# GpSimd residual step: the spacer ahead of the accumulating DMA, and a small scratch tensor for it

A Trainium2 kernel in raw Bass, reviewed for correctness before it was run.

## The reference

~~~python
import numpy as np
import jax
import jax.numpy as jnp
def _softmax(x, axis=-1):
    return jax.nn.softmax(x, axis=axis)
def _gelu(x):
    return jax.nn.gelu(x, approximate=True)
def _silu(x):
    return jax.nn.silu(x)
def _sigmoid(x):
    return jax.nn.sigmoid(x)
def _layernorm(x, axis=-1, eps=1e-05):
    m = jnp.mean(x, axis=axis, keepdims=True)
    v = jnp.var(x, axis=axis, keepdims=True)
    return (x - m) / jnp.sqrt(v + eps)
def _scatter_add(tgt, idx, src, axis=0):
    return tgt.at[idx].add(src)
def _segment_sum(src, seg, n):
    return jax.ops.segment_sum(src, seg, n)
kernel_name = 'mk_metaformer_d1_conv_nchw256_r2_1e14a9'
def setup_inputs(seed: int=0):
    np.random.seed(seed)
    _w = jnp.asarray
    def _rec_inputs():
        import jax
        import jax.numpy as jnp
        _gk = jax.random.key(seed)
        x = -0.0002091 + 1 * jax.random.normal(jax.random.fold_in(_gk, 1), (32, 128, 56, 56), jnp.float32)
        return x
    x = _rec_inputs()
    def _L0_conv_setup():
        import jax, jax.numpy as jnp
        import numpy as np
        EPS = 1e-05
        @jax.custom_vjp
        def sign_a(x):
            return jnp.sign(x)
        def _sign_a_fwd(x):
            return (jnp.sign(x), x)
        def _sign_a_bwd(x, g):
            return (g * (jnp.abs(x) <= 1.0).astype(g.dtype),)
        sign_a.defvjp(_sign_a_fwd, _sign_a_bwd)
        @jax.custom_vjp
        def sign_w(x):
            return jnp.sign(x)
        def _sign_w_fwd(x):
            return (jnp.sign(x), None)
        def _sign_w_bwd(_, g):
            return (g,)
        sign_w.defvjp(_sign_w_fwd, _sign_w_bwd)
        def quant_weight_W2(w):
            wc = jnp.clip(w - jnp.mean(w, axis=1, keepdims=True), -1.0, 1.0)
            alpha = jnp.mean(jnp.abs(wc), axis=(1, 2, 3), keepdims=True)
            return sign_w(wc) * alpha
        key = jax.random.key(seed)
        kx, kw, kb, kg, kbt = jax.random.split(key, 5)
        x = jax.random.normal(kx, (32, 128, 56, 56), jnp.float32)
        w = jax.random.normal(kw, (128, 128, 3, 3), jnp.float32) * 0.05
        b = jax.random.normal(kb, (128,), jnp.float32) * 0.01
        gamma = 1.0 + 0.1 * jax.random.normal(kg, (128,), jnp.float32)
        beta = 0.1 * jax.random.normal(kbt, (128,), jnp.float32)
        return {'x': x, 'w': w, 'b': b, 'gamma': gamma, 'beta': beta}
    _L0_conv_all = _L0_conv_setup()
    _L0_conv_in = {k: v for k, v in _L0_conv_all.items() if k in ('w', 'b', 'gamma', 'beta')}
    del _L0_conv_all
    def _L0_ffn_setup():
        import jax, jax.numpy as jnp
        import numpy as np
        B, S, D = (8, 2048, 128)
        H = 4 * D
        CAPACITY = 0.5
        key = jax.random.key(seed)
        ks = jax.random.split(key, 6)
        x = jax.random.normal(ks[0], (B, S, D), dtype=jnp.float32)
        attention_mask = jnp.zeros((B, 1, 1, S), dtype=jnp.float32)
        wr = jax.random.normal(ks[1], (D, 1), dtype=jnp.float32) * 0.02
        br = jnp.zeros((1,), dtype=jnp.float32)
        w1 = jax.random.normal(ks[2], (D, H), dtype=jnp.float32) * 0.02
        b1 = jnp.zeros((H,), dtype=jnp.float32)
        w2 = jax.random.normal(ks[3], (H, D), dtype=jnp.float32) * 0.02
        b2 = jnp.zeros((D,), dtype=jnp.float32)
        return {'x': x, 'attention_mask': attention_mask, 'wr': wr, 'br': br, 'w1': w1, 'b1': b1, 'w2': w2, 'b2': b2}
    _L0_ffn_all = _L0_ffn_setup()
    _L0_ffn_in = {k: v for k, v in _L0_ffn_all.items() if k in ('attention_mask', 'wr', 'br', 'w1', 'b1', 'w2', 'b2')}
    del _L0_ffn_all
    return {'x': x, 'L0_conv_w': _L0_conv_in['w'], 'L0_conv_b': _L0_conv_in['b'], 'L0_conv_gamma': _L0_conv_in['gamma'], 'L0_conv_beta': _L0_conv_in['beta'], 'L0_ffn_attention_mask': _L0_ffn_in['attention_mask'], 'L0_ffn_wr': _L0_ffn_in['wr'], 'L0_ffn_br': _L0_ffn_in['br'], 'L0_ffn_w1': _L0_ffn_in['w1'], 'L0_ffn_b1': _L0_ffn_in['b1'], 'L0_ffn_w2': _L0_ffn_in['w2'], 'L0_ffn_b2': _L0_ffn_in['b2']}
def reference(x, L0_conv_w, L0_conv_b, L0_conv_gamma, L0_conv_beta, L0_ffn_attention_mask, L0_ffn_wr, L0_ffn_br, L0_ffn_w1, L0_ffn_b1, L0_ffn_w2, L0_ffn_b2):
    import jax
    import jax.numpy as jnp
    def _L0_conv_ref(x, w, b, gamma, beta):
        import jax, jax.numpy as jnp
        import numpy as np
        EPS = 1e-05
        @jax.custom_vjp
        def sign_a(x):
            return jnp.sign(x)
        def _sign_a_fwd(x):
            return (jnp.sign(x), x)
        def _sign_a_bwd(x, g):
            return (g * (jnp.abs(x) <= 1.0).astype(g.dtype),)
        sign_a.defvjp(_sign_a_fwd, _sign_a_bwd)
        @jax.custom_vjp
        def sign_w(x):
            return jnp.sign(x)
        def _sign_w_fwd(x):
            return (jnp.sign(x), None)
        def _sign_w_bwd(_, g):
            return (g,)
        sign_w.defvjp(_sign_w_fwd, _sign_w_bwd)
        def quant_weight_W2(w):
            wc = jnp.clip(w - jnp.mean(w, axis=1, keepdims=True), -1.0, 1.0)
            alpha = jnp.mean(jnp.abs(wc), axis=(1, 2, 3), keepdims=True)
            return sign_w(wc) * alpha
        xa = sign_a(x)
        wq = quant_weight_W2(w)
        y = jax.lax.conv_general_dilated(xa, wq, window_strides=(1, 1), padding=[(1, 1), (1, 1)], dimension_numbers=('NCHW', 'OIHW', 'NCHW'))
        y = y + b[None, :, None, None]
        mean = jnp.mean(y, axis=(0, 2, 3), keepdims=True)
        var = jnp.var(y, axis=(0, 2, 3), keepdims=True)
        y = (y - mean) * jax.lax.rsqrt(var + EPS)
        y = y * gamma[None, :, None, None] + beta[None, :, None, None]
        return jax.nn.relu(y)
    def _L0_ffn_ref(x, attention_mask, wr, br, w1, b1, w2, b2):
        import jax, jax.numpy as jnp
        import numpy as np
        B, S, D = (8, 2048, 128)
        H = 4 * D
        CAPACITY = 0.5
        b, s, d = x.shape
        weights = (jnp.einsum('bsd,do->bso', x, wr) + br)[..., 0]
        k = max(1, int(CAPACITY * s))
        kk = k - 1 if k > 1 else 1
        _, idx = jax.lax.top_k(weights, k)
        sel_idx = idx[:, :kk]
        sel = jnp.take_along_axis(x, sel_idx[:, :, None], axis=1)
        h = jax.nn.gelu(jnp.einsum('bkd,dh->bkh', sel, w1) + b1)
        y = jnp.einsum('bkh,hd->bkd', h, w2) + b2
        w_sel = jnp.take_along_axis(weights, sel_idx, axis=1)
        y = y * w_sel[..., None]
        batch_idx = jnp.arange(b)[:, None]
        processed = jnp.zeros_like(x).at[batch_idx, sel_idx].set(y)
        return processed + x
    def _gn(v, G=32, eps=1e-05):
        B_, C_, H_, W_ = v.shape
        g = v.reshape(B_, G, C_ // G, H_, W_)
        m = jnp.mean(g, axis=(2, 3, 4), keepdims=True)
        s = jnp.var(g, axis=(2, 3, 4), keepdims=True)
        return ((g - m) / jnp.sqrt(s + eps)).reshape(v.shape)
    def _ln_c(v, eps=1e-06):
        m = jnp.mean(v, axis=1, keepdims=True)
        s = jnp.var(v, axis=1, keepdims=True)
        return (v - m) / jnp.sqrt(s + eps)
    def _ln_t(v, eps=1e-05):
        m = jnp.mean(v, axis=-1, keepdims=True)
        s = jnp.var(v, axis=-1, keepdims=True)
        return (v - m) / jnp.sqrt(s + eps)
    def _to_tokens(v):
        B_, C_, H_, W_ = v.shape
        return v.reshape(B_, C_, H_ * W_).transpose(0, 2, 1)
    def _from_tokens(t, like):
        B_, C_, H_, W_ = like.shape
        return t.transpose(0, 2, 1).reshape(B_, C_, H_, W_)
    x = x + _L0_conv_ref(_ln_c(x), L0_conv_w, L0_conv_b, L0_conv_gamma, L0_conv_beta)
    t = _to_tokens(x)
    t = t + _L0_ffn_ref(_ln_t(t), L0_ffn_attention_mask, L0_ffn_wr, L0_ffn_br, L0_ffn_w1, L0_ffn_b1, L0_ffn_w2, L0_ffn_b2)
    x = _from_tokens(t, x)
    return x
_drawn_inputs = setup_inputs
def setup_inputs(seed=0):
    import zlib
    import numpy as np
    out = dict(_drawn_inputs(seed))
    spreads = {'L0_ffn_b1': (0.0, 0.8), 'L0_ffn_b2': (0.0, 0.8)}
    factors = {'L0_conv_b': 8.0, 'L0_ffn_wr': 8.0, 'L0_ffn_w1': 8.0, 'L0_ffn_w2': 8.0}
    for name, (base, spread) in spreads.items():
        noise = np.random.default_rng([zlib.crc32(name.encode()), seed]).standard_normal(out[name].shape)
        drawn = base * np.exp(spread * noise) if base else spread * noise
        out[name] = jnp.asarray(drawn.astype(out[name].dtype))
    for name, factor in factors.items():
        out[name] = (out[name] * factor).astype(out[name].dtype)
    return out
~~~

## The kernel before

This version passed the check below.

Parts that the change does not touch are left out, as marked.

~~~python
import numpy as np
import concourse.bass as bass
from concourse import mybir
from contextlib import ExitStack
C = 128
SIDE = 56
TOK = SIDE * SIDE
ROWS = 8
T = ROWS * SIDE
NCH = TOK // T
TAPS = 9
PAD = SIDE + 2
TILE = 112
NT = TOK // TILE
TPG = T // TILE
HID = 512
NB = HID // C
TOP = max(1, int(0.5 * TOK)) - 1
HALF = (NCH + 1) // 2
CAND = 16
SUB = C // CAND
SLEN = TOK // SUB
ROUNDS = 8
MR_ROWS, MR_COLS = 98, 32
EPS = 1e-5
PIECES = 3
T_SCALE = 1024.0
W_TOP = 2.0 ** 14
K_ID, K_CEN, K_STRI, K_TRIU, K_ONES, K_CAND, K_CIDX, K_MHALF, K_END = (
    0, 128, 256, 384, 416, 544, 560, 561, 561 + NT)
def constants():
    t = np.zeros((C, K_END), np.float32)
    p, q = np.arange(C)[:, None], np.arange(C)[None, :]
    t[:, K_ID:K_ID + C] = p == q
    t[:, K_CEN:K_CEN + C] = (p == q) - 1.0 / C
    t[:, K_CAND:K_CAND + CAND - 1] = p % CAND == q[:, 1:CAND]
    t[:, K_STRI:K_STRI + C] = p < q
    t[:, K_TRIU:K_TRIU + MR_COLS] = p <= q[:, :MR_COLS]
    t[:, K_ONES:K_ONES + C] = 1.0
    t[:, K_CIDX] = np.arange(C) % CAND
    t[:, K_MHALF:K_END] = -0.5
    return t
POS = 2 * NB * NCH
RELU_AT = [9, 14, 18, 22, 37, 39, 45]
TRANSPOSE_AT = [1, 3, 4, 5, 9, 10, 11]
VAR_AT = 14
STAT_AT = 23
NORM_AT = [31, 39, 47, 54, 63, 71, 76]
BASE_AT = [34, 42, 52, 58, 65, 73, 79]
ROUTER_AT = [15, 16, 17, 20, 21, 23, 27]
COUNT_AT = [35, 39, 42, 46, 50, 53, 58, 61]
MASK_AT = 66
SCAN_AT = 69
OUT_AT = [19, 24, 29, 33, 38, 45, 52]
def block_kernel(nc, consts, x_in, cw_in, cb_in, gamma_in, beta_in, wr_in, br_in, w1_in, b1_in,
                 w2_in, b2_in, out, n_img):
    f32, f32r = mybir.dt.float32, mybir.dt.float32r
    bf16, f16, i32 = mybir.dt.bfloat16, mybir.dt.float16, mybir.dt.int32
    ALU = mybir.AluOpType
    ACT = mybir.ActivationFunctionType
    AX = mybir.AxisListType
    x_v = x_in.rearrange("b c h w -> (b c) (h w)")
    out_v = out.rearrange("b c h w -> (b c) (h w)")
    y_dram = nc.dram_tensor("y_int", [n_img * C, TOK], f16).ap()
    w_dram = nc.dram_tensor("w_row", [n_img, TOK], f32).ap()
    with ExitStack() as ctx:
        def sb(name, shape, dt):
            return ctx.enter_context(nc.sbuf_tensor(name, shape, dt))
        def sem(name):
            return ctx.enter_context(nc.semaphore(name))
        kt = sb("kt", [C, K_END], f32)
        ident = kt[:, K_ID:K_ID + C]
        centre_r = sb("centre_r", [C, C], f32r)
        ones_b = sb("ones_b", [C, C], bf16)
        cwT = sb("cwT", [C, TAPS, C], bf16)
        w1_h = sb("w1_h", [C, HID], f16)
        w1_l = sb("w1_l", [C, HID], f16)
        w1_s = sb("w1_s", [C, HID], f32)
        w2_c = sb("w2_c", [C, NB, C], f32)
        b1c = sb("b1c", [C, NB], f32)
        cols = sb("cols", [C, 8], f32)
        cb_c, gamma_c, beta_c, b2_c, wr_c, br_c = (cols[:, i:i + 1] for i in range(6))
        wsel_h = sb("wsel_h", [C, 2 * C], f16)
        wsel_l = sb("wsel_l", [C, 2 * C], f16)
        wr_s = sb("wr_s", [C, 1], f32)
        norms = sb("norms", [C, 2], f32)
        roots = sb("roots", [C, 2], f32)
        up = sb("up", [C, 2], f32)
        undo = sb("undo", [C, 2], f32)
        sm = sb("sm", [C, 32], f32)
        (bound, abs_sum, bn_ve, bn_r, mean_y, bias_d) = (sm[:, i:i + 1] for i in range(6))
        half = sm[:, 6:8]
        squares = sm[:, 8:10]
        wmean = sm[:, 16:16 + TAPS]
        bn_mv = sm[:, 26:28]
        ident_b = sb("ident_b", [C, C], bf16)
        steps = sb("steps", [C, ROUNDS], f32)
        candc = sb("candc", [C, ROUNDS], f32)
        neg_b = sb("neg_b", [C, 1], f32)
        cand0 = sb("cand0", [C, 1], f32)
        alpha = sb("alpha", [C, 1], f32)
        bn_s = sb("bn_s", [C, 1], f32)
        bn_t = sb("bn_t", [C, 1], f32)
        xb = [sb(f"xb{b}", [C, TOK], f32) for b in range(2)]
        y16 = [sb(f"y16{b}", [C, TOK], f16) for b in range(2)]
        base = [sb(f"base{b}", [C, TOK], f32) for b in range(2)]
        yo = [sb(f"yo{b}", [C, TOK], f32) for b in range(2)]
        th = sb("th", [C, TOK], f16)
        tl = sb("tl", [C, TOK], f16)
        sg = [yo[b][:, 0:PAD * PAD // 2].bitcast(bf16).rearrange("p (r w) -> p r w", w=PAD) for b in range(2)]
        bnst = base[0][:, 0:n_img * NCH * 6].rearrange("p (g s) -> p g s", s=6)
        xh = [sb(f"xh{b}", [C, T], f32r) for b in range(2)]
        xl = [sb(f"xl{b}", [C, T], f32r) for b in range(2)]
        zr = [sb(f"zr{b}", [C, T], f32) for b in range(2)]
        ur = [sb(f"ur{b}", [C, T], f32) for b in range(2)]
        tr = [sb(f"tr{b}", [C, T], f32) for b in range(2)]
        hs = [sb(f"hs{b}", [C, NB, T], f32) for b in range(2)]
        cw, cwc = (o[:, TOK - C * TAPS:TOK] for o in yo)
        cwa = base[1][:, 0:C * TAPS]
        cws = base[1][:, C * TAPS:C * TAPS * 3 // 2].bitcast(bf16).rearrange("o (t i) -> o t i", i=C)
        w1_f = base[1][:, 2 * C * TAPS:2 * C * TAPS + HID]
        rows = sb("rows", [C, TOK], bf16)
        st = sb("st", [TILE, NT, 6], f32)
        stw = sb("stw", [TILE, 6, NT], f32)
        rm = sb("rm", [TILE, 2, NT], f32)
        rms = sb("rms", [NT, PIECES, 2, TILE], bf16)
        rrest = sb("rrest", [NT, 2, TILE], f32)
        wrow = sb("wrow", [NCH, T], f32)
        wse = sb("wse", [C, SLEN], f32)
        junk = sb("junk", [C, SLEN], bf16)
        wk = sb("wk", [MR_ROWS, MR_COLS], f32)
        mk = sb("mk", [MR_ROWS, 8, MR_COLS], f32)
        mks = sb("mks", [MR_ROWS, PIECES, MR_COLS], bf16)
        grest = sb("grest", [MR_ROWS, MR_COLS], f32)
        et = sb("et", [MR_COLS, MR_ROWS], f32)
        srch = sb("srch", [C, 8], f32)
        lo_c, cand_c, rowg_c, rowe_c, off_c, idx_c = (srch[:, i:i + 1] for i in range(6))
        cnt_c = sb("cnt_c", [C, 1], f16)
        cand_sel = sb("cand_sel", [C, CAND - 1], f16)
        reached = sb("reached", [C, CAND - 1], f32)
        ps = ctx.enter_context(nc.psum_tensor("ps", [C, 8, 512], f32))
        H_BANK, Y_BANK, T_BANK, BC0, BC1 = 0, 4, 5, 6, 7
        CEN_BANK, CONV_BANK = 0, 2
        ties_sb = mk[:, 2, :]
        cnt_ps = ps[:, T_BANK, 0:CAND - 1]
        off_ps = ps[0:MR_ROWS, T_BANK, T:T + 1]
        cw_loaded = sem("cw_loaded")
        kt_loaded = sem("kt_loaded")
        x0_begun = sem("x0_begun")
        params_in = sem("params_in")
        prep = sem("prep")
        prep_pool = sem("prep_pool")
        squares_ready = sem("squares_ready")
        squares_summed = sem("squares_summed")
        bound_ready = sem("bound_ready")
        bound_rooted = sem("bound_rooted")
        cw_centred = sem("cw_centred")
        abs_summed = sem("abs_summed")
        cw_signed = sem("cw_signed")
        cw_transposed = sem("cw_transposed")
        tables_ready = sem("tables_ready")
        var_bn_ready = sem("var_bn_ready")
        bn_rooted = sem("bn_rooted")
        cw_ready = sem("cw_ready")
        border_clear = sem("border_clear")
        x_in_s = [sem(f"x_in{b}") for b in range(2)]
        xh_ready = sem("xh_ready")
        split_ready = sem("split_ready")
        centred = sem("centred")
        signed = sem("signed")
        conv_done = sem("conv_done")
        y_copied = sem("y_copied")
        bn_taken = sem("bn_taken")
        y_saved = [sem(f"y_saved{b}") for b in range(2)]
        coef_ready = sem("coef_ready")
        xy_in = [[sem(f"xy_in{b}_{part}") for part in range(2)] for b in range(2)]
        relu_ready = sem("relu_ready")
        x1_ready = [sem(f"x1_ready{i}") for i in range(2)]
        transposed = sem("transposed")
        stats_taken = sem("stats_taken")
        stat_step = sem("stat_step")
        var_ready = sem("var_ready")
        rstd_ready = sem("rstd_ready")
        mr_ready = sem("mr_ready")
        stat_rows = sem("stat_rows")
        rms_h = sem("rms_h")
        rms_ready = sem("rms_ready")
        norm_rows_in = sem("norm_rows_in")
        bc_stats = sem("bc_stats")
        u_ready = sem("u_ready")
        t_ready = sem("t_ready")
        base_ready = sem("base_ready")
        th_ready = sem("th_ready")
        tl_ready = sem("tl_ready")
        w_done = sem("w_done")
        w_taken = sem("w_taken")
        w_saved = sem("w_saved")
        w_search_in = sem("w_search_in")
        w_mask_in = sem("w_mask_in")
        part_counts = sem("part_counts")
        counts_summed = sem("counts_summed")
        search_step = sem("search_step")
        mask_step = sem("mask_step")
        ties_ready = sem("ties_ready")
        ties_t = sem("ties_t")
        ties_copied = sem("ties_copied")
        ties_scanned = sem("ties_scanned")
        gate_ready = sem("gate_ready")
        gate_rows_in = sem("gate_rows_in")
        bc_gate = sem("bc_gate")
        h_done = sem("h_done")
        h_ready = sem("h_ready")
        y_done = sem("y_done")
        y_taken = sem("y_taken")
        gated = sem("gated")
        out_ready = sem("out_ready")
# ... lines 217 to 225 left out
                body(n, n % 2)
            turns = (last - first) // 2
            with eng.Fori(0, turns) as k:
                body(k * 2 + first, first % 2)
                body(k * 2 + (first + 1), (first + 1) % 2)
            for n in range(first + 2 * turns, hi):
                body(n, n % 2)
        def is_int(n):
            return isinstance(n, int)
        def has(n, low=0, high=n_img):
            return not is_int(n) or low <= n < high
        def cut(t, c, size=T):
            return t[:, c * size:(c + 1) * size]
        LOW_PART_AT = [p + 1 for p in NORM_AT]
        def due(table, shift, n, b, pos):
            steps = [table] if is_int(table) else table
            found = []
            for at, m, mb in ((pos, n + shift, (b + shift) % 2), (pos + POS, n + shift - 1, (b + shift + 1) % 2)):
                if at in steps and has(m):
                    found.append((m, mb, steps.index(at)))
            return found
        def done(table, shift, n, pos):
            steps = [table] if is_int(table) else table
            if is_int(n):
                return sum((m - shift) * POS + p < n * POS + pos for m in range(n_img) for p in steps)
            return (n + shift) * len(steps) + (sum(p < pos for p in steps) - sum(p - POS >= pos for p in steps))
        MASK_STEPS = 9
        PART = (slice(0, HALF * T), slice(HALF * T, TOK))
        P1 = (1, n_img - 1)
        P2 = (3, n_img - 3)
        block = ctx.enter_context(nc.Block())
        @block.sync
        def _(sp):
            sp.dma_start(cw, cw_in.rearrange("o i h w -> o (i h w)")).then_inc(cw_loaded, 16)
            sp.dma_start(xb[0][:, 0:HALF * T], x_v[0:C, 0:HALF * T]).then_inc(x0_begun, 16)
            sp.dma_start(xb[0][:, HALF * T:TOK], x_v[0:C, HALF * T:TOK]).then_inc(x_in_s[0], 16)
            sp.dma_start(xb[1][:, :], x_v[C:2 * C, :]).then_inc(x_in_s[1], 16)
            sp.dma_start(w1_f, w1_in).then_inc(params_in, 16)
            sp.dma_start(w2_c[:, :, :], w2_in.rearrange("(n p) d -> p n d", p=C)).then_inc(params_in, 16)
            for i, p in enumerate((cb_in, gamma_in, beta_in, b2_in)):
                sp.dma_start(cols[:, i:i + 1], p.rearrange("(c a) -> c a", a=1)).then_inc(params_in, 16)
            sp.dma_start(wr_c, wr_in).then_inc(params_in, 16)
            sp.dma_start(br_c, br_in.rearrange("(a n) -> a n", a=1).to_broadcast([C, 1])).then_inc(params_in, 16)
            for j in range(NB):
                sp.dma_start(b1c[:, j:j + 1], b1_in[j * C:(j + 1) * C].rearrange("(c a) -> c a", a=1)
                             ).then_inc(params_in, 16)
            def load_x(n, b, part):
                sp.dma_start(xb[b][:, PART[part]], x_v[bass.ds(n * C, C), PART[part]]).then_inc(xy_in[b][part], 16)
            def load_y(n, b, part):
                sp.dma_start(y16[b][:, PART[part]], y_dram[bass.ds(n * C, C), PART[part]]
                             ).then_inc(xy_in[b][part], 16)
            def phase1(n, b):
                sp.wait_ge(split_ready, (n + 1) * NCH)
                if has(n + 2):
                    sp.dma_start(xb[b][:, :], x_v[bass.ds((n + 2) * C, C), :]).then_inc(x_in_s[b], 16)
                else:
                    for part in range(2):
                        load_x(n + 2 - n_img, b, part)
                sp.wait_ge(y_copied, (n + 1) * NCH)
                sp.dma_start(y_dram[bass.ds(n * C, C), :], y16[b][:, :]).then_inc(y_saved[b], 16)
            pairs(sp, phase1, 1, n_img - 2, 0, n_img)
            for b in range(2):
                sp.wait_ge(y_saved[b], 16 * (n_img // 2))
                sp.wait_ge(bn_taken, (n_img - 1 + b) * NCH)
                for part in range(2):
                    load_y(b, b, part)
            def store(n, b, part):
                sp.wait_ge(out_ready, n * NCH + (HALF, NCH)[part])
                sp.dma_start(out_v[bass.ds(n * C, C), PART[part]], yo[b][:, PART[part]]).then_inc(out_saved[b], 16)
            def phase2(n, b):
                if has(n + 2, 2):
                    sp.wait_ge(base_ready, n * NCH + HALF)
                    load_x(n + 2, b, 0)
                    load_y(n + 2, b, 0)
                if has(n - 1):
                    sp.wait_ge(gate_ready, n)
                    for s in range(PIECES):
                        sp.dma_start(rows[64 + s:65 + s, :].rearrange("a (r t) -> a r t", t=MR_COLS),
                                     mks[:, s, :]).then_inc(gate_rows_in, 16)
                if has(n + 1):
                    sp.wait_ge(rms_ready, n + 2)
                    for q in range(2):
                        for s in range(PIECES):
                            sp.dma_start(rows[32 * q + s:32 * q + s + 1, :].rearrange("a (j p) -> a j p", p=TILE),
                                         rms[:, s, q, :]).then_inc(norm_rows_in, 16)
                if has(n):
                    sp.wait_ge(w_taken, n + 1)
                    sp.dma_start(w_dram[bass.ds(n, 1), :].rearrange("a (c t) -> (a c) t", t=T),
                                 wrow[:, :]).then_inc(w_saved, 16)
                    sp.wait_ge(w_saved, (n + 1) * 16)
                    w_n = w_dram[bass.ds(n, 1), :]
                    sp.dma_start(wse[:, :], w_n.rearrange("a (s t) -> s a t", s=SUB).to_broadcast([SUB, CAND, SLEN])
                                 ).then_inc(w_search_in, 16)
                    sp.dma_start(wk[:, :], w_n.rearrange("a (r t) -> (a r) t", t=MR_COLS)).then_inc(w_mask_in, 16)
                if has(n + 2, 2):
                    sp.wait_ge(base_ready, (n + 1) * NCH)
                    load_x(n + 2, b, 1)
                    load_y(n + 2, b, 1)
                if has(n - 1):
                    store(n - 1, 1 - b, 0)
                    store(n - 1, 1 - b, 1)
            pairs(sp, phase2, *P2, -2, n_img + 1)
            for b in range(2):
                sp.wait_ge(out_saved[b], 32 * (n_img // 2))
        @block.gpsimd
        def _(pool):
            for b in range(2):
                nc.gpsimd.memset(sg[b], 0.0).then_inc(border_clear, 1)
            nc.gpsimd.memset(wsel_h[:, :], 0.0).then_inc(prep_pool, 1)
            nc.gpsimd.memset(wsel_l[:, :], 0.0).then_inc(prep_pool, 1)
            pool.wait_ge(bound_ready, 1)
            nc.gpsimd.tensor_tensor(roots[:, :], norms[:, :], half, ALU.pow).then_inc(bound_rooted, 1)
            pool.wait_ge(var_bn_ready, 1)
            nc.gpsimd.tensor_tensor(bn_r, bn_ve, kt[:, K_MHALF:K_MHALF + 1], ALU.pow).then_inc(bn_rooted, 1)
            def residual(n, b, c):
                pool.wait_ge(prep_pool, 2)
                pool.wait_ge(relu_ready, n * NCH + c + 1)
                nc.gpsimd.dma_start(cut(xb[b], c), zr[(b + c) % 2][:, :],
                                    accum_op=ALU.add).then_inc(x1_ready[(b + c) % 2], 16)
            def low_part(n, b, c):
                pool.wait_ge(th_ready, n * NCH + c + 1)
                nc.gpsimd.tensor_tensor(cut(tl, c), tr[(b + c) % 2][:, :], cut(th, c),
                                        ALU.subtract).then_inc(tl_ready, 1)
            def add_base(m, b, c):
                g = m * NCH + c
                pool.wait_ge(gated, g + 1)
                pool.wait_ge(base_ready, g + 1)
                nc.gpsimd.tensor_tensor(cut(yo[b], c), cut(yo[b], c), cut(base[b], c),
                                        ALU.add).then_inc(out_ready, 1)
            def phase2(n, b):
                for pos in range(POS):
                    for m, mb, _ in due(VAR_AT + 1, 1, n, b, pos):
                        pool.wait_ge(var_ready, m + 1)
                        nc.gpsimd.tensor_tensor(rm[:, 0, :], stw[:, 5, :], kt[0:TILE, K_MHALF:K_END],
                                                ALU.pow).then_inc(rstd_ready, 1)
                    for m, mb, c in due(RELU_AT, 2, n, b, pos):
                        residual(m, mb, c)
                    for m, mb, c in due(LOW_PART_AT, 1, n, b, pos):
                        if has(m - 1):
                            pool.wait_ge(h_done, ((m - 1) * NCH + c + 1) * NB)
                            pool.wait_ge(w_done, m)
                        low_part(m, mb, c)
                    for m, mb, c in due([p + 1 for p in OUT_AT], -1, n, b, pos):
                        add_base(m, mb, c)
            pairs(pool, phase2, *P2, -2, n_img + 1)
        @block.scalar
        def _(act):
            act.dma_start(kt[:, :], consts).then_inc(kt_loaded, 16)
            act.wait_ge(cw_centred, 1)
            nc.scalar.activation(cwa, cwc, ACT.Abs, accum_out=abs_sum).then_inc(abs_summed, 1)
            nc.scalar.activation(cws, cwc.rearrange("o (i t) -> o t i", t=TAPS),
                                 ACT.Sign).then_inc(cw_signed, 1)
            for t in range(TAPS):
                act.wait_ge(cw_transposed, t + 1)
                nc.scalar.activation(cwT[:, t, :], ps[:, t % 2, 0:C // 2].bitcast(bf16),
                                     ACT.Copy).then_inc(cw_ready, 1)
            def sign(n, b, c):
                g = n * NCH + c
                act.wait_ge(centred, g + 1)
                if c == 0:
                    if has(n - 2):
                        act.wait_ge(conv_done, (n - 1) * NCH)
                    if is_int(n) and n < 2:
                        act.wait_ge(border_clear, n + 1)
                bank = CEN_BANK + (b + c) % 2
                nc.scalar.activation(sg[b][:, 1 + c * ROWS:1 + (c + 1) * ROWS, 1:1 + SIDE],
                                     ps[:, bank, 0:T].rearrange("p (r w) -> p r w", w=SIDE),
                                     ACT.Sign).then_inc(signed, 1)
            for c in range(NCH):
                sign(0, 0, c)
            def phase1(n, b):
                for c in range(NCH):
                    act.wait_ge(conv_done, n * NCH + c + 1)
                    if c == 0 and has(n - 2):
                        act.wait_ge(y_saved[b], (n - b) * 8)
                        act.wait_ge(bn_taken, (n - 1) * NCH)
                    nc.scalar.activation(cut(y16[b], c), ps[:, CONV_BANK + (b + c) % 2, 0:T],
                                         ACT.Copy).then_inc(y_copied, 1)
                    if has(n + 1):
                        sign(n + 1, 1 - b, c)
            pairs(act, phase1, 3, n_img - 1, 0, n_img)
            act.wait_ge(coef_ready, 2)
            def phase2(n, b):
                for pos in range(POS):
                    slot, j = divmod(pos, 2 * NB)
                    if j < NB and has(n):
                        g = n * NCH + slot
                        act.wait_ge(h_done, g * NB + j + 1)
                        if j == 0:
                            wait_count(act, y_done, g - 1)
                        nc.scalar.activation(hs[(b + slot) % 2][:, j, :], ps[:, H_BANK + j, 0:T],
                                             ACT.Gelu_apprx_tanh, bias=b1c[:, j:j + 1],
                                             scale=undo[:, 1:2]).then_inc(h_ready, 1)
                    if j == 2 * NB - 1 and (has(n) and slot > 0 or slot == 0 and has(n - 1)):
                        c = (slot - 1) % NCH
                        m, mb = (n, b) if slot > 0 else (n - 1, 1 - b)
                        act.wait_ge(y_done, m * NCH + c + 1)
                        if c == 0 and has(m - 2):
                            act.wait_ge(out_saved[mb], (m - mb) * 16)
                        nc.scalar.activation(cut(yo[mb], c), ps[:, Y_BANK, 0:T], ACT.Identity,
                                             bias=b2_c).then_inc(y_taken, 1)
                    for m, mb, c in due(RELU_AT, 2, n, b, pos):
                        if c in (0, HALF):
                            act.wait_ge(xy_in[mb][c // HALF], (m - mb) * 16 + 32)
                        await_x1(act, m, mb, c - 2)
                        nc.scalar.activation(zr[(mb + c) % 2][:, :], cut(y16[mb], c), ACT.Relu,
                                             bias=bn_t[:, :], scale=bn_s[:, :]).then_inc(relu_ready, 1)
                    for m, mb, c in due(LOW_PART_AT, 1, n, b, pos):
                        if has(m - 1):
                            act.wait_ge(h_done, ((m - 1) * NCH + c + 1) * NB)
                            act.wait_ge(w_done, m)
                        act.wait_ge(t_ready, m * NCH + c + 1)
                        nc.scalar.activation(cut(th, c), tr[(mb + c) % 2][:, :], ACT.Copy).then_inc(th_ready, 1)
            pairs(act, phase2, *P2, -2, n_img + 1)
        @block.vector
        def _(dve):
            done = [0]
            def link(ins):
                done[0] += 1
                ins.then_inc(prep, 1)
                dve.wait_ge(prep, done[0])
            V = nc.vector
            dve.wait_ge(kt_loaded, 16)
            V.tensor_copy(ident_b[:, :], ident).then_inc(tables_ready, 1)
            V.tensor_copy(centre_r[:, :], kt[:, K_CEN:K_CEN + C]).then_inc(tables_ready, 1)
            def split(n, b, c):
                g = n * NCH + c
                if is_int(n) and n == 0:
                    if c in (0, HALF):
                        dve.wait_ge(x_in_s[0] if c else x0_begun, 16)
                elif c == 0:
                    dve.wait_ge(x_in_s[b], (n - b) * 8 + 16)
                wait_count(dve, centred, g - 1)
# ... lines 459 to 463 left out
            dve.wait_ge(cw_loaded, 16)
            link(V.tensor_reduce(wmean, cw.rearrange("o (i t) -> o t i", t=TAPS), AX.X, ALU.add))
            link(V.tensor_scalar(wmean, wmean, 1.0 / C, None, ALU.mult))
            cw3 = cw.rearrange("o (i t) -> o i t", t=TAPS)
# ... lines 468 to 489 left out
            dve.wait_ge(params_in, 16 * N_PARAMS)
            V.tensor_copy(cand_sel[:, :], kt[:, K_CAND:K_CAND + CAND - 1])
            V.tensor_copy(ones_b[:, :], kt[:, K_ONES:K_ONES + C])
            V.memset(half, 0.5)
            V.tensor_tensor(squares[:, 0:1], wr_c, wr_c, ALU.mult)
            link(V.tensor_tensor(w1_s[:, :], w1_f, w1_f, ALU.mult))
            V.tensor_reduce(squares[:, 1:2], w1_s[:, :], AX.X, ALU.add).then_inc(squares_ready, 1)
            phase1(1, 1)
            dve.wait_ge(squares_summed, 1)
            link(V.tensor_scalar(norms[:, :], ps[:, BC0, 0:2], float(C), 1e-30, ALU.mult, ALU.add))
            V.tensor_scalar(norms[:, 1:2], norms[:, 1:2], 1.0 / C, None, ALU.mult).then_inc(bound_ready, 1)
            phase1(2, 0)
# ... lines 502 to 508 left out
            link(V.tensor_scalar(wr_s[:, :], wr_c, up[:, 0:1], None, ALU.mult))
            dve.wait_ge(prep_pool, 2)
            V.tensor_copy(w1_h[:, :], w1_s[:, :])
            link(V.tensor_copy(wsel_h[:, C:C + 1], wr_s[:, :]))
            V.tensor_tensor(w1_l[:, :], w1_s[:, :], w1_h[:, :], ALU.subtract)
            link(V.tensor_tensor(wsel_l[:, C:C + 1], wr_s[:, :], wsel_h[:, C:C + 1], ALU.subtract))
            link(V.scalar_tensor_tensor(lo_c, br_c, -1.0, br_c, ALU.mult, ALU.max))
            link(V.tensor_tensor(bound, roots[:, 0:1], lo_c, ALU.add))
            link(V.tensor_scalar(bound.bitcast(i32), bound.bitcast(i32), 0x7F800000, None, ALU.bitwise_and))
            link(V.tensor_scalar(neg_b[:, :], bound, -2.0, None, ALU.mult))
            for r in range(ROUNDS):
                last = V.tensor_scalar(steps[:, r:r + 1], neg_b[:, :], -2.0 / CAND ** (r + 1), None, ALU.mult)
            link(last)
            link(V.tensor_scalar(candc[:, :], steps[:, :], kt[:, K_CIDX:K_CIDX + 1], None, ALU.mult))
            link(V.tensor_tensor(cand0[:, :], neg_b[:, :], candc[:, 0:1], ALU.add))
            pairs(dve, phase1, 3, n_img - 1, 3, n_img)
            batch_stats(n_img - 1, (n_img - 1) % 2, NCH - 1)
# ... lines 526 to 528 left out
            link(V.tensor_scalar(alpha[:, :], abs_sum, 1.0 / (C * TAPS), None, ALU.mult))
            link(V.scalar_tensor_tensor(mean_y, bn_mv[:, 0:1], alpha[:, :], cb_c, ALU.mult, ALU.add))
            link(V.tensor_scalar(bn_ve, bn_mv[:, 1:2], alpha[:, :], alpha[:, :], ALU.mult, ALU.mult))
            V.tensor_scalar(bn_ve, bn_ve, EPS, None, ALU.add).then_inc(var_bn_ready, 1)
            link(V.tensor_tensor(bias_d, cb_c, mean_y, ALU.subtract))
            dve.wait_ge(bn_rooted, 1)
            link(V.tensor_tensor(bn_r, bn_r, gamma_c, ALU.mult))
            V.tensor_tensor(bn_s[:, :], bn_r, alpha[:, :], ALU.mult).then_inc(coef_ready, 1)
            V.scalar_tensor_tensor(bn_t[:, :], bias_d, bn_r, beta_c, ALU.mult, ALU.add).then_inc(coef_ready, 1)
            def tile_stats(m, c):
                dve.wait_ge(transposed, m * NCH + c + 1)
# ... lines 540 to 542 left out
            STAT_STEPS = 6
# ... lines 544 to 547 left out
            def token_variance(m):
                dve.wait_ge(stats_taken, (m + 1) * NCH)
                V.tensor_tensor(mean2, st[:, :, 1], st[:, :, 4], ALU.add)
                link_stat(V.tensor_tensor(dif, st[:, :, 1], st[:, :, 4], ALU.subtract), m, 1)
                V.tensor_tensor(m2sum, st[:, :, 2], st[:, :, 5], ALU.add)
                link_stat(V.tensor_tensor(sq, dif, dif, ALU.mult), m, 2)
                link_stat(V.scalar_tensor_tensor(var_c, sq, C / 4.0, m2sum, ALU.mult, ALU.add), m, 3)
                V.tensor_scalar(ve_c, var_c, 1.0 / C / T_SCALE ** 2, EPS / T_SCALE ** 2, ALU.mult,
                                ALU.add).then_inc(var_ready, 1)
            def mean_over_std(m):
                dve.wait_ge(rstd_ready, m + 1)
# ... lines 559 to 579 left out
            def token_base(m, b, c):
# ... lines 581 to 585 left out
                V.scalar_tensor_tensor(cut(base[b], c), tr[ring][:, :], 1.0 / T_SCALE, cut(xb[b], c), ALU.mult,
                                       ALU.add).then_inc(base_ready, 1)
            def take_router(n):
                dve.wait_ge(w_done, n + 1)
                if has(n - 1):
                    dve.wait_ge(w_saved, n * 16)
                V.tensor_scalar(wrow[:, :], ps[0:NCH, T_BANK, 0:T], undo[0:NCH, 0:1], br_c[0:NCH, :],
                                ALU.mult, ALU.add).then_inc(w_taken, 1)
            SEARCH_STEPS = 3 * ROUNDS - 1
            def count_above(n, r):
# ... lines 596 to 599 left out
                with nc.allow_low_precision(reason="integers up to SLEN"):
                    V.tensor_scalar(junk[:, :], wse[:, :], cand0[:, :] if r == 0 else cand_c, None, ALU.is_ge,
                                    ALU.add, accum_out=cnt_c[:, :]).then_inc(part_counts, 1)
            def choose(n, r):
                dve.wait_ge(counts_summed, n * ROUNDS + r + 1)
                V.tensor_scalar(reached[:, :], cnt_ps, float(TOP), None, ALU.is_ge, ALU.add,
                                accum_out=idx_c).then_inc(search_step, 1)
            def raise_end(n, r):
                dve.wait_ge(search_step, n * SEARCH_STEPS + 3 * r + 1)
                V.tensor_scalar(lo_c, idx_c, steps[:, r:r + 1], neg_b[:, :] if r == 0 else lo_c,
                                ALU.mult, ALU.add).then_inc(search_step, 1)
            def next_candidate(n, r):
                dve.wait_ge(search_step, n * SEARCH_STEPS + 3 * r + 2)
                if r + 1 < ROUNDS:
                    V.tensor_scalar(cand_c, lo_c, candc[:, r + 1:r + 2], None, ALU.add).then_inc(search_step, 1)
            above, at_least, ties, keep, chosen, gate = (mk[:, i, :] for i in range(6))
            R = slice(0, MR_ROWS)
# ... lines 617 to 619 left out
            def find_ties(n):
# ... lines 621 to 624 left out
                link_mask(V.tensor_tensor(ties, at_least, above, ALU.subtract), n, 2)
                V.tensor_reduce(rowg_c[R, :], above, AX.X, ALU.add)
                V.tensor_reduce(rowe_c[R, :], ties, AX.X, ALU.add).then_inc(ties_ready, 1)
            def copy_ties(n):
                dve.wait_ge(ties_t, n + 1)
                V.tensor_copy(et[:, :], ps[0:MR_COLS, T_BANK, 0:MR_ROWS])
                V.tensor_copy(off_c[R, :], off_ps).then_inc(ties_copied, 1)
            def gates(n):
                dve.wait_ge(ties_scanned, n + 1)
                dve.wait_ge(ties_copied, n + 1)
                link_mask(V.tensor_scalar(keep, ps[R, T_BANK, C:C + MR_COLS], off_c[R, :], float(TOP),
                                          ALU.add, ALU.is_le), n, 3)
                link_mask(V.tensor_tensor(keep, keep, ties, ALU.mult), n, 4)
                link_mask(V.tensor_tensor(chosen, above, keep, ALU.add), n, 5)
                link_mask(V.tensor_tensor(gate, chosen, wk[:, :], ALU.mult), n, 6)
                link_mask(V.tensor_copy(mks[:, 0, :], gate), n, 7)
# ... lines 641 to 689 left out
        def _(pe):
            M = nc.tensor.matmul
# ... lines 692 to 723 left out
            pe.wait_ge(squares_ready, 1)
            M(ps[:, BC0, 0:2], kt[:, K_ONES:K_ONES + C], squares, start=True, stop=True).then_inc(squares_summed, 1)
            pairs(pe, phase1, *P1, 1, n_img)
            pe.wait_ge(y_copied, n_img * NCH)
# ... lines 728 to 801 left out
            def transpose_ties(n):
                pe.wait_ge(ties_ready, n + 1)
                R = slice(0, MR_ROWS)
                nc.tensor.transpose(ps[0:MR_COLS, T_BANK, 0:MR_ROWS], ties_sb, ident[R, R])
                M(off_ps, kt[R, K_ONES:K_ONES + MR_ROWS], rowg_c[R, :], start=True, stop=False)
                M(off_ps, kt[R, K_STRI:K_STRI + MR_ROWS], rowe_c[R, :], start=False, stop=True).then_inc(ties_t, 1)
            def scan_ties(n):
                pe.wait_ge(ties_copied, n + 1)
                M(ps[0:MR_ROWS, T_BANK, C:C + MR_COLS], et[:, :], kt[0:MR_COLS, K_TRIU:K_TRIU + MR_COLS],
                  start=True, stop=True).then_inc(ties_scanned, 1)
            def phase2(n, b):
# ... lines 813 to 838 left out
N_PARAMS = 12
_INS = ["x", "L0_conv_w", "L0_conv_b", "L0_conv_gamma", "L0_conv_beta", "L0_ffn_wr", "L0_ffn_br",
        "L0_ffn_w1", "L0_ffn_b1", "L0_ffn_w2", "L0_ffn_b2"]
def kernel(**inputs):
# ... lines 843 to 848 left out
    args = [nc.dram_tensor(name, a.shape, mybir.dt.from_np(a.dtype), kind="ExternalInput").ap()
            for name, a in arrays.items()]
    shape = arrays["x"].shape
    args.append(nc.dram_tensor("result", shape, mybir.dt.float32, kind="ExternalOutput").ap())
# ... lines 853 to 856 left out
~~~

## The change

The residual step adds the ReLU output in `zr` to the image in `xb` with an accumulating DMA issued from GpSimd. A wait on GpSimd's own start-up memsets, which is long satisfied by phase 2, is dropped. In its place a one-element add into a scratch `gap` runs between the `relu_ready` wait and the DMA, so a real engine instruction separates the two. The arithmetic of the block is meant to stay the same.

~~~diff
--- before.py
+++ after.py
@@ -97,8 +97,9 @@
         steps = sb("steps", [C, ROUNDS], f32)
         candc = sb("candc", [C, ROUNDS], f32)
         neg_b = sb("neg_b", [C, 1], f32)
         cand0 = sb("cand0", [C, 1], f32)
+        gap = sb("gap", [1, 1], f32)
         alpha = sb("alpha", [C, 1], f32)
         bn_s = sb("bn_s", [C, 1], f32)
         bn_t = sb("bn_t", [C, 1], f32)
         xb = [sb(f"xb{b}", [C, TOK], f32) for b in range(2)]
@@ -337,10 +338,10 @@
             nc.gpsimd.tensor_tensor(roots[:, :], norms[:, :], half, ALU.pow).then_inc(bound_rooted, 1)
             pool.wait_ge(var_bn_ready, 1)
             nc.gpsimd.tensor_tensor(bn_r, bn_ve, kt[:, K_MHALF:K_MHALF + 1], ALU.pow).then_inc(bn_rooted, 1)
             def residual(n, b, c):
-                pool.wait_ge(prep_pool, 2)
                 pool.wait_ge(relu_ready, n * NCH + c + 1)
+                nc.gpsimd.tensor_tensor(gap[:, :], kt[0:1, 0:1], kt[0:1, 0:1], ALU.add)
                 nc.gpsimd.dma_start(cut(xb[b], c), zr[(b + c) % 2][:, :],
                                     accum_op=ALU.add).then_inc(x1_ready[(b + c) % 2], 16)
             def low_part(n, b, c):
                 pool.wait_ge(th_ready, n * NCH + c + 1)
~~~

## The check

The check is the build for the chip, then a run in the instruction-level simulator with its race detector on. The run must end, and the outputs must be finite and agree with the reference within bounds. The ways it can end:

A. it passes
B. a data race: two accesses to the same memory (SBUF, PSUM or DRAM) that nothing orders, a PSUM bank conflict among them
C. a semaphore race: a wait that different increments can meet, or an increment or clear that is not ordered with a wait and can change what the wait sees
D. deadlock or hang: instructions wait on each other for ever, whether the build finds the cycle, the simulator stops, or the run times out
E. NaN or inf turns up in an output or on the way
F. wrong values: finite, but they differ from the reference by more than the check allows
G. a read of memory that was never written or still holds another tile's data, or an access out of bounds
H. the build refuses the kernel: no space, an operand or instruction that the hardware rules do not allow, or a check of the builder such as low-precision accumulation
I. the chip stops the program with an error

## The review, before the run

**The dropped wait.** `prep_pool` counts two increments, from the memsets of `wsel_h` and `wsel_l`. `residual` touches neither tensor. The writer that needs the memsets finished is VectorE, which has its own `dve.wait_ge(prep_pool, 2)` before it writes column `C` of each. The memsets of `sg`, which lie in `yo`, also come earlier on GpSimd. `sign` waits on `border_clear` for them, and GpSimd next writes `yo` in `add_base` after `gated`, downstream of that chain. No ordering is lost.

**`xb` and `zr` around the DMA.** The DMA reads `zr[(b + c) % 2]` and reads and writes `cut(xb[b], c)`. ScalarE waits for `xy_in` at chunks 0 and `HALF`, then writes `zr` and increments `relu_ready`. GpSimd still executes `pool.wait_ge(relu_ready, n * NCH + c + 1)` ahead of the DMA in program order. Both the SP load and the ReLU write therefore precede it. Reuse of `zr` two chunks later is held by `await_x1(act, m, mb, c - 2)`, which is unchanged. Each chunk's DMA names different columns of `xb`, so two accumulates in flight do not share bytes.

**Counts.** With 32 images and `NCH` = 7 there are 224 residual calls. Each still raises one of the two `x1_ready` semaphores by 16. The new add has no `then_inc`, so no total changes, inside the loop or in the peeled trips. It waits on nothing of its own, so it adds no edge that could close a cycle; it only delays GpSimd slightly.

**Reads of the new add.** Both inputs are `kt[0:1, 0:1]`, the identity's corner, 1.0. GpSimd never waits on `kt_loaded` itself. VectorE does so first, and GpSimd has since passed `pool.wait_ge(var_bn_ready, 1)`, which VectorE raises later. The existing `pow` with `kt[:, K_MHALF:K_MHALF + 1]` relies on the same chain. Nothing writes `kt` again. The value 2.0 is finite and is never read.

**Write after write on `gap`: the place that deserves the least trust.** All 224 adds write the same four bytes. Residuals 4 and 5 stand at `RELU_AT` positions 37 and 39. No other GpSimd compute falls between them: `LOW_PART_AT` gives 32 and 40, the output adds give 34 and 39, and at 39 the residual comes first in the loop body. The `zr` chain links chunk c with c - 2 only, so no completion semaphore separates neighbouring adds.

Program order is the remaining protection. The Trainium skill's GPSIMD Engine Reference says the hazard between consecutive Pool instructions arises when one core reads partitions that another core wrote. Here the only partition is 0, always owned by core 0, which finishes its share of one instruction before starting the next. Nothing reads `gap`, so the stale-read hazard that `link` guards against on VectorE cannot arise. The kernel before already has two PE matmuls writing `off_ps` back to back without a wait, though that is accumulation on another engine. A detector that demands a completion wait even for same-engine overwrites would report this as a race.

**Build rules and space.** The operands are SBUF float32, one partition, one element, all starting at partition 0; no PSUM is involved. The tensor adds four bytes per partition before any padding. The large tensors (`xb`, `y16`, `base`, `yo`, `th`, `tl`, `hs`, `rows`, the rings) come to about 139 KB, and the total is near 160 KB of roughly 208 KiB usable. Any later address shift is a multiple of 4 bytes, so float32 and two-byte operands stay aligned.

**Numerics.** No value on the path to `out` changes.

The one open question is how strictly the detector treats ordered overwrites on one engine. The memory behaviour itself looks sound.

A 0.69, B 0.22, C 0.01, D 0.02, E 0.01, F 0.02, G 0.01, H 0.01, I 0.01

Forecast: A

## The result

The version failed with a data race.

~~~text
RaceCondition: Single-core race (core 0)
WRITE(gap) without proper synchronization with prior op WRITE(gap) which is Pool instruction #12, but this WRITE is only synchronized with Pool instructions through #11.
Prior Instruction I-453 :  PL TensorTensor wait:S[relu_ready]>=1 out=[dt.float32@gap_set:[[1, 1], [1, 1]]] in=[dt.float32@kt_set:[[589, 1], [1, 1]], dt.float32@kt_set:[[589, 1], [1, 1]]] op=AluOpType.add 
Current Instruction I-456 :  PL TensorTensor wait:S[relu_ready]>=2 out=[dt.float32@gap_set:[[1, 1], [1, 1]]] in=[dt.float32@kt_set:[[589, 1], [1, 1]], dt.float32@kt_set:[[589, 1], [1, 1]]] op=AluOpType.add 
Prior Instruction Traceback:
  File
~~~

## The repair

A later version passed the same check. Against the failing version:

~~~diff
--- before.py
+++ after.py
@@ -171,18 +171,19 @@
         signed = sem("signed")
         conv_done = sem("conv_done")
         y_copied = sem("y_copied")
         bn_taken = sem("bn_taken")
         y_saved = [sem(f"y_saved{b}") for b in range(2)]
         coef_ready = sem("coef_ready")
         xy_in = [[sem(f"xy_in{b}_{part}") for part in range(2)] for b in range(2)]
         relu_ready = sem("relu_ready")
         x1_ready = [sem(f"x1_ready{i}") for i in range(2)]
+        gap_passed = sem("gap_passed")
         transposed = sem("transposed")
         stats_taken = sem("stats_taken")
         stat_step = sem("stat_step")
         var_ready = sem("var_ready")
         rstd_ready = sem("rstd_ready")
         mr_ready = sem("mr_ready")
         stat_rows = sem("stat_rows")
         rms_h = sem("rms_h")
         rms_ready = sem("rms_ready")
@@ -334,19 +335,20 @@
                 nc.gpsimd.memset(sg[b], 0.0).then_inc(border_clear, 1)
             nc.gpsimd.memset(wsel_h[:, :], 0.0).then_inc(prep_pool, 1)
             nc.gpsimd.memset(wsel_l[:, :], 0.0).then_inc(prep_pool, 1)
             pool.wait_ge(bound_ready, 1)
             nc.gpsimd.tensor_tensor(roots[:, :], norms[:, :], half, ALU.pow).then_inc(bound_rooted, 1)
             pool.wait_ge(var_bn_ready, 1)
             nc.gpsimd.tensor_tensor(bn_r, bn_ve, kt[:, K_MHALF:K_MHALF + 1], ALU.pow).then_inc(bn_rooted, 1)
             def residual(n, b, c):
                 pool.wait_ge(relu_ready, n * NCH + c + 1)
-                nc.gpsimd.tensor_tensor(gap[:, :], kt[0:1, 0:1], kt[0:1, 0:1], ALU.add)
+                wait_count(pool, gap_passed, n * NCH + c)
+                nc.gpsimd.tensor_tensor(gap[:, :], kt[0:1, 0:1], kt[0:1, 0:1], ALU.add).then_inc(gap_passed, 1)
                 nc.gpsimd.dma_start(cut(xb[b], c), zr[(b + c) % 2][:, :],
                                     accum_op=ALU.add).then_inc(x1_ready[(b + c) % 2], 16)
             def low_part(n, b, c):
                 pool.wait_ge(th_ready, n * NCH + c + 1)
                 nc.gpsimd.tensor_tensor(cut(tl, c), tr[(b + c) % 2][:, :], cut(th, c),
                                         ALU.subtract).then_inc(tl_ready, 1)
             def add_base(m, b, c):
                 g = m * NCH + c
                 pool.wait_ge(gated, g + 1)
~~~

## Which parts matter

Each of these was run through the same check:

- only the part of the repair at lines 180 to 180 (from `transposed = sem("transposed")`) of the failing version: failed with a data race, as before

## Why

**The fault.** `residual` writes one shared scratch element in every call:

`nc.gpsimd.tensor_tensor(gap[:, :], kt[0:1, 0:1], kt[0:1, 0:1], ALU.add)`

The add raises no semaphore of its own. Each later call rewrites the same four bytes, and at call 1 nothing proves that the previous write has ended. The detector asks for that proof even between two compute instructions of one engine, where that engine is GpSimd, VectorE or ScalarE.

**Which two writes.** The wait value is `n * NCH + c + 1`. The prior instruction waits for `S[relu_ready]>=1`, so it is image 0, chunk 0. The current one waits for `S[relu_ready]>=2`, so it is image 0, chunk 1. `phase2` runs from -2, and `due(RELU_AT, 2, n, b, pos)` gives m = 0 on trip n = -2, at positions 9 and 14. On that trip the other GpSimd work has m = -1 (the power), m = -1 or -2 (the low part) or m = -3 (the output add), and `has` rejects all of them. Between the two adds GpSimd therefore issues only the chunk 0 DMA and the wait for `relu_ready`.

**Why the wait does not help.** `relu_ready` is raised by ScalarE after its ReLU. For chunk 1 ScalarE calls `await_x1(act, m, mb, c - 2)` with c - 2 = -1, which for image 0 names no earlier residual. That second increment says nothing about the first `gap` add. The tool reports this: the prior write is Pool instruction #12, and the current one is synchronized only through #11.

**The contrast in the same kernel.** Other scratch tensors are rewritten too, but with completion waits on the way. `reached` is written by `choose`, which raises `search_step`, and `raise_end` waits for that count. `cut(tl, c)` is rewritten for the next image only after `h_done` and `w_done`. The change added a rewritten tensor without such a chain.

**The repair.** Two lines in `residual` do the work and need each other:

- `.then_inc(gap_passed, 1)` on the add makes its completion visible.
- `wait_count(pool, gap_passed, n * NCH + c)` before the add waits for it. Call g = n * 7 + c follows exactly g earlier adds, so a count of g means all of them have ended. For g = 0 there is nothing to wait for.

The declaration `gap_passed = sem("gap_passed")` is needed for the name. The run with that line alone failed with the same race, as it must, since no instruction uses the semaphore. The two `residual` lines were not run one without the other. The repair does not bring back `pool.wait_ge(prep_pool, 2)`, and it passes, so the dropped wait had no part in the fault.

The repair establishes a real order between the writes, rather than hiding the pair from the checker. It does not make the DMA wait for its own add; that ordering was never in question here.

**What is not settled.** The report stops at the first pair, so it does not show which later pairs would also be reported. It does not show which Pool instruction #11 is. The definitions of `wait_count` and `await_x1` are in parts left out; the repaired run passing is the evidence that a `wait_count` of 0 is harmless.

## On a chip

Probably only the checker objects. By the code every add writes the same value, 2.0, to `gap` and nothing reads it, so the order of the writes cannot change a result; the Trainium skill's GPSIMD Engine Reference adds that partition 0 always belongs to the same core, while its stale-read hazard concerns partitions that a different core wrote. No chip run is shown.

## The review in hindsight

The review named the cause and the place: "no completion semaphore separates neighbouring adds". It still chose A and gave B 0.22.

The step that went wrong is the weight given to "Program order is the remaining protection." The review judged this mainly by asking what the silicon would do, while the check runs a race detector that wants a completion order. Whether GpSimd program order satisfies that detector, which the review left as its open question, was not tested against the kernel. The precedent offered, two matmuls into `off_ps`, is accumulation on another engine, as the review itself said.

The code held better evidence. VectorE's `link` waits on its own engine's increment. `choose` and `raise_end` pass `search_step` between instructions of one engine. `cut(tl, c)` is rewritten by GpSimd only behind `h_done`. Against these, a tensor written 224 times with no `then_inc` stands out.

The review's unseparated pair, chunks 4 and 5, is right by the tables, but it is not the first. Chunks 0 and 1 of image 0, on trip n = -2, already have no GpSimd compute between them, and that is the pair the tool reported.

## What to carry to other kernels

In hand-synchronized code, treat a scratch tensor that nobody reads like any other buffer: each rewrite by GpSimd, VectorE or ScalarE needs a wait that depends on the completion of the previous write, or an explicit drain, even on the same engine. When a change adds an instruction inside a repeated body, look for its `then_inc` and for the wait that uses it; a wait on another engine's progress does not count unless that progress depends on the earlier write. Declaring a semaphore orders nothing. Keep the question whether the chip would compute the right value apart from whether the race detector can prove the order.
